# A change to a kernel

A Trainium2 kernel in Tile for eight cores. Each change is traced through the code before it is run; then its result is given, and at the end why.

## The inputs

From the reference program:

~~~python
kernel_name = 'mk_xattn_ffn_d2_seqx_r8_af16db'
~~~

The reference program's inputs, by name, type and shape, before any split over the cores:

~~~text
x: bfloat16 [32, 128, 128]
ctx_1024: bfloat16 [32, 128, 128]
mask_BxS2_fk1: bfloat16 [32, 128]
L0_xattn_Wq: bfloat16 [128, 128]
L0_xattn_bq: bfloat16 [128]
L0_xattn_Wk: bfloat16 [128, 128]
L0_xattn_bk: bfloat16 [128]
L0_xattn_Wv: bfloat16 [128, 128]
L0_xattn_bv: bfloat16 [128]
L0_xattn_Wo: bfloat16 [128, 128]
L0_xattn_bo: bfloat16 [128]
L0_ffn_gate_w: bfloat16 [32, 128]
L0_ffn_w1: bfloat16 [32, 128, 96]
L0_ffn_w3: bfloat16 [32, 128, 96]
L0_ffn_w2: bfloat16 [32, 96, 128]
L0_ffn_e_bias: bfloat16 [32]
L1_xattn_Wq: bfloat16 [128, 1024]
L1_xattn_Wk: bfloat16 [128, 1024]
L1_xattn_Wv: bfloat16 [128, 1024]
L1_xattn_Wo: bfloat16 [1024, 128]
L1_ffn_gate_w: bfloat16 [128, 8]
L1_ffn_w1: bfloat16 [8, 128, 64]
L1_ffn_w3: bfloat16 [8, 128, 64]
L1_ffn_w2: bfloat16 [8, 64, 128]
L1_ffn_ws1: bfloat16 [128, 128]
L1_ffn_ws3: bfloat16 [128, 128]
L1_ffn_ws2: bfloat16 [128, 128]
~~~

## The kernel

This version passes the check below.

~~~python
import concourse.bass as bass
import concourse.tile as tile
from concourse import mybir
F32 = mybir.dt.float32
BF = mybir.dt.bfloat16
HF = mybir.dt.float16
I32 = mybir.dt.int32
ACTF = mybir.ActivationFunctionType
ALU = mybir.AluOpType
AX = mybir.AxisListType
NB = 4
S = 128
D = 128
T = NB * S
H = 16
def input_shard_spec():
    c = ("core_a", "core_b", "hbm")
    return {
        "x": (c, None, None),
        "ctx_1024": (c, None, None),
        "mask_BxS2_fk1": (c, None),
    }
def bc(ap, axis, n):
    a = ap.unsqueeze(axis)
    shape = list(a.shape)
    shape[axis] = n
    return a.to_broadcast(shape)
def kernel(tc, ins, outs):
    nc = tc.nc
    out = outs[0]
    DV, AC, PO, PE = nc.vector, nc.scalar, nc.gpsimd, nc.tensor
    with tc.sbuf_pool(name="const", bufs=1) as cp, tc.sbuf_pool(name="work", bufs=2) as wk, \
            tc.psum_pool(name="pa", bufs=5) as pap, tc.psum_pool(name="pm", bufs=1) as pmp, \
            tc.psum_pool(name="py", bufs=1) as pyp:
        def pa():
            return pap.tile([128, 512], F32, name="a", tag="a")
        def pm(hf=0, dtype=F32):
            return pmp.tile([128, 512 if dtype == F32 else 1024], dtype, name="m%d" % hf, tag="m%d" % hf)
        def py():
            return pyp.tile([128, 512], F32, name="y", tag="y")
        ctx_sb = cp.tile([128, NB, D], BF, name="ctx_sb")
        x_sb = cp.tile([128, NB, D], BF, name="x_sb")
        w0n = cp.tile([128, 4, D], BF, name="w0n")
        gate0n = cp.tile([32, D], BF, name="gate0n")
        bqk = cp.tile([128, 3], BF, name="bqk")
        mask = cp.tile([128, NB], BF, name="mask")
        maskq = cp.tile([128, 2, 2], BF, name="maskq")
        bo_row = cp.tile([1, D], BF, name="bo_row")
        ebias = cp.tile([128, 32], BF, name="ebias")
        wq1 = cp.tile([128, 1024], BF, name="wq1")
        wk1 = cp.tile([128, 1024], BF, name="wk1")
        wv1 = cp.tile([128, 1024], BF, name="wv1")
        wo1 = cp.tile([128, 8, D], BF, name="wo1")
        f_w1 = cp.tile([128, 3072], BF, name="f_w1")
        f_w3 = cp.tile([128, 3072], BF, name="f_w3")
        f_w2 = cp.tile([128, 8, 3, D], BF, name="f_w2")
        g1 = cp.tile([128, 8], BF, name="g1")
        m_w1 = cp.tile([128, 640], BF, name="m_w1")
        m_w3 = cp.tile([128, 640], BF, name="m_w3")
        m_w2 = cp.tile([128, 5, D], BF, name="m_w2")
        SY, SC, GP = nc.sync, nc.scalar, nc.gpsimd
        ident = cp.tile([128, 128], BF, name="ident")
        identh = cp.tile([128, 128], HF, name="identh")
        ones = cp.tile([128, 128], BF, name="ones")
        nhalf = cp.tile([128, 2], F32, name="nhalf")
        DV.memset(ones[:], 1.0)
        SY.dma_start(out=ctx_sb[:], in_=ins["ctx_1024"][:, :, :].rearrange("b s d -> s b d"))
        SC.dma_start(out=x_sb[:].rearrange("p (h i) d -> p h (i d)", h=2),
                     in_=ins["x"][:, :, :].flatten_outer_dims().rearrange("(h p i) d -> p h (i d)", h=2, i=2))
        PO.affine_select(out=ident[:], in_=ones[:], pattern=[[-1, 128]], compare_op=ALU.is_equal,
                         fill=0.0, base=0, channel_multiplier=1)
        SY.dma_start(out=w0n[:, 1, :], in_=ins["L0_xattn_Wk"][:, :])
        SC.dma_start(out=w0n[:, 0, :], in_=ins["L0_xattn_Wq"][:, :])
        SY.dma_start(out=bqk[:, 1:2], in_=ins["L0_xattn_bk"][:].unsqueeze(1))
        SC.dma_start(out=bqk[:, 0:1], in_=ins["L0_xattn_bq"][:].unsqueeze(1))
        SY.dma_start(out=w0n[:, 2, :], in_=ins["L0_xattn_Wv"][:, :])
        SC.dma_start(out=w0n[:, 3, :], in_=ins["L0_xattn_Wo"][:, :])
        GP.dma_start(out=bqk[:, 2:3], in_=ins["L0_xattn_bv"][:].unsqueeze(1))
        GP.dma_start(out=bo_row[:], in_=ins["L0_xattn_bo"][:].unsqueeze(0))
        GP.dma_start(out=mask[:], in_=ins["mask_BxS2_fk1"][:, :].rearrange("b s -> s b"))
        GP.dma_start(out=maskq[:], in_=ins["mask_BxS2_fk1"][:, :].flatten().rearrange("(h p i) -> p h i", h=2, i=2))
        GP.dma_start(out=ebias[:], in_=ins["L0_ffn_e_bias"][:].partition_broadcast(128))
        SY.dma_start(out=gate0n[:], in_=ins["L0_ffn_gate_w"][:, :])
        SY.dma_start(out=wk1[:], in_=ins["L1_xattn_Wk"][:, :])
        SY.dma_start(out=wv1[:], in_=ins["L1_xattn_Wv"][:, :])
        DV.memset(nhalf[:], -0.5)
        DV.tensor_copy(identh[:], ident[:])
        jmask = cp.tile([128, 4], F32, name="jmask")
        DV.tensor_reduce(out=jmask[:], in_=ident[:].rearrange("p (i j e) -> p j i e", i=4, j=4, e=8),
                         axis=AX.XY, op=ALU.add)
        half = 16 * 96
        for c in range(2):
            for w, k in ((f_w1, "w1"), (f_w3, "w3")):
                SY.dma_start(out=w[:, c * half:(c + 1) * half].rearrange("h (e i) -> h e i", e=16),
                             in_=ins["L0_ffn_" + k][16 * c:16 * (c + 1), :, :].rearrange("e h i -> h e i"))
            SY.dma_start(out=f_w2[:, 4 * c:4 * c + 4, :, :],
                         in_=ins["L0_ffn_w2"][16 * c:16 * (c + 1), :, :].flatten_outer_dims().rearrange("(eh p ih) h -> p eh ih h", eh=4, ih=3))
        SY.dma_start(out=wq1[:], in_=ins["L1_xattn_Wq"][:, :])
        SY.dma_start(out=wo1[:], in_=ins["L1_xattn_Wo"][:, :].rearrange("(c p) d -> p c d", p=128))
        SY.dma_start(out=g1[:], in_=ins["L1_ffn_gate_w"][:, :])
        SY.dma_start(out=m_w1[:, 0:512].rearrange("p (e i) -> p e i", e=8), in_=ins["L1_ffn_w1"][:, :, :].rearrange("e d h -> d e h"))
        SY.dma_start(out=m_w3[:, 0:512].rearrange("p (e i) -> p e i", e=8), in_=ins["L1_ffn_w3"][:, :, :].rearrange("e d h -> d e h"))
        SY.dma_start(out=m_w2[:, 0:4, :], in_=ins["L1_ffn_w2"][:, :, :].flatten_outer_dims().rearrange("(c p) d -> p c d", p=128))
        SY.dma_start(out=m_w1[:, 512:640], in_=ins["L1_ffn_ws1"][:, :])
        SY.dma_start(out=m_w3[:, 512:640], in_=ins["L1_ffn_ws3"][:, :])
        SY.dma_start(out=m_w2[:, 4, :], in_=ins["L1_ffn_ws2"][:, :])
        def transpose(out_, in_, p=128):
            PE.transpose(out_, in_, (ident if in_.dtype == BF else identh)[0:p, 0:p])
        xb = cp.tile([128, NB, D], F32, name="xb")
        x1 = cp.tile([128, NB, D], F32, name="x1")
        x2 = cp.tile([128, NB, D], F32, name="x2")
        x3 = cp.tile([128, NB, D], F32, name="x3")
        xo = cp.tile([128, NB, D], BF, name="xo")
        recs = cp.tile([128, 2, NB, H], F32, name="recs")
        k1T = cp.tile([128, 8, T], HF, name="k1T")
        v1 = cp.tile([128, NB, 1024], HF, name="v1")
        maskf = cp.tile([128, NB], F32, name="maskf")
        maskqf = cp.tile([128, 2, 2], F32, name="maskqf")
        def two(t, hf):
            return t[:, 2 * hf:2 * hf + 2, :].rearrange("p a b -> p (a b)")
        def layernorm_T(src, hf, perm=False, masked=False, evac=None):
            st = wk.tile([128, 2, 6], F32, name="st", bufs=3)
            mv = wk.tile([128, 2, 2], F32, name="mv", bufs=3)
            rstd = wk.tile([128, 2], F32, name="rstd", bufs=3)
            xh = wk.tile([128, 2, D], HF, name="xh", bufs=3)
            for i in range(2):
                DV.bn_stats(st[:, i, :], src[:, 2 * hf + i, :])
            for i in range(2):
                DV.bn_aggr(mv[:, i, :], st[:, i, :])
            DV.tensor_scalar(rstd[:], mv[:, :, 1], 1e-5, None, op0=ALU.add)
            PO.tensor_tensor(rstd[:], rstd[:], nhalf[:], op=ALU.pow)
            if masked:
                DV.tensor_tensor(rstd[:], rstd[:], maskqf[:, hf, :], op=ALU.mult)
            for i in range(2):
                DV.tensor_scalar(xh[:, i, :], src[:, 2 * hf + i, :], mv[:, i, 0:1], rstd[:, i:i + 1],
                                 op0=ALU.subtract, op1=ALU.mult)
            tp = pm(hf, HF)
            for i in range(2):
                transpose(tp[:, i * 128:(i + 1) * 128], xh[:, i, :])
            xT = wk.tile([128, 256], HF, name="xT", bufs=6)
            if perm:
                DV.tensor_copy(xT[:].rearrange("d (b i p) -> d i b p", b=2, i=2), tp[:, 0:256].rearrange("d (i b p) -> d i b p", b=2, i=2))
            else:
                DV.tensor_copy(xT[:], tp[:, 0:256])
            return xT
        w0T = cp.tile([128, 4, D], BF, name="w0T")
        gate0T = cp.tile([128, 32], BF, name="gate0T")
        ctxT = cp.tile([128, T], BF, name="ctxT")
        kb = cp.tile([128, T], HF, name="kb")
        km = cp.tile([128, 4, T], HF, name="km")
        v0 = cp.tile([128, NB, H, 9], HF, name="v0")
        bqkf = cp.tile([128, 2], F32, name="bqkf")
        bvr = cp.tile([128, 128], BF, name="bvr")
        bias_t = cp.tile([128, 128], F32, name="bias_t")
        sel0 = cp.tile([32, 8, 128], HF, name="sel0")
        sel1 = cp.tile([8, 4, 128], HF, name="sel1")
        ctxm = cp.tile([128, NB, D], BF, name="ctxm")
        ctxmT = cp.tile([128, T], BF, name="ctxmT")
        def pa16(dtype):
            return pap.tile([128, 1024], dtype, name="a", tag="a")
        def prelude():
            t = pa16(BF)
            for b in range(NB):
                transpose(t[:, b * 128:(b + 1) * 128], ctx_sb[:, b, :])
            AC.copy(ctxT[:], t[:, 0:512])
            xa = layernorm_T(x_sb, 0, perm=True)
            t = pa16(BF)
            for i in (1, 0, 2, 3):
                transpose(t[:, i * 128:(i + 1) * 128], w0n[:, i, :])
            DV.tensor_copy(w0T[:, 0:2, :].rearrange("p a b -> p (a b)"), t[:, 0:256])
            DV.tensor_copy(bqkf[:], bqk[:, 0:2])
            AC.copy(w0T[:, 2:4, :].rearrange("p a b -> p (a b)"), t[:, 256:512])
            kp = pa()
            PE.matmul(kp[:], lhsT=w0T[:, 1, :], rhs=ctxT[:], start=True, stop=True)
            q = [None, None]
            for hf in range(2):
                c = slice(256 * hf, 256 * hf + 256)
                if hf == 0:
                    AC.activation(kb[:, c], kp[:, c], ACTF.Identity, bias=bqkf[:, 1:2])
                    q[0] = qproj0(0, xa)
                    PO.memset(v0[:, :, :, 8:9], 1.0)
                    t = pa()
                    for b in range(NB):
                        PE.matmul(t[:, b * 128:(b + 1) * 128], lhsT=ctxT[:, b * 128:(b + 1) * 128], rhs=w0T[:, 2, :], start=True, stop=True)
                    AC.copy(v0[:, :, :, 0:8], t[:].rearrange("p (b h d) -> p b h d", b=NB, h=H))
                else:
                    AC.activation(kb[:, c], kp[:, c], ACTF.Identity, bias=bqkf[:, 1:2])
                    xb_ = layernorm_T(x_sb, 1, perm=True)
                for j in range(4):
                    DV.tensor_scalar(km[:, j, c], kb[:, c], jmask[:, j:j + 1], None, op0=ALU.mult)
            q[1] = qproj0(1, xb_)
            return q
        def prep_late():
            PO.tensor_tensor(bvr[:], ones[:], bqk[:, 2:3].to_broadcast([128, 128]), op=ALU.mult)
            t = pa()
            PE.matmul(t[:, 0:128], lhsT=bvr[:], rhs=w0T[:, 3, :], start=True, stop=False)
            PE.matmul(t[:, 0:128], lhsT=ones[0:1, :], rhs=bo_row[:], start=False, stop=True)
            DV.tensor_copy(bias_t[:], t[:, 0:128])
            for hf in range(2):
                h = slice(2 * hf, 2 * hf + 2)
                PO.tensor_tensor(xb[:, h, :], x_sb[:, h, :], bc(bias_t[:], 1, 2), op=ALU.add)
        def prep_kv():
            PO.tensor_copy(maskf[:], mask[:])
            PO.tensor_copy(maskqf[:], maskq[:])
            PO.tensor_copy(sel0[:].rearrange("e a (l i) -> e (a l) i", l=4), bc(ident[0:32, 0:32], 2, 32))
            PO.tensor_copy(sel1[:].rearrange("e a (l i) -> e (a l) i", l=2), bc(ident[0:8, 0:8], 2, 64))
            for b in range(NB):
                DV.tensor_scalar(ctxm[:, b, :], ctx_sb[:, b, :], maskf[:, b:b + 1], None, op0=ALU.mult)
            t = pa16(BF)
            for b in range(NB):
                transpose(t[:, b * 128:(b + 1) * 128], ctxm[:, b, :])
            transpose(t[:, 512:544], gate0n[:], 32)
            DV.tensor_copy(gate0T[:], t[:, 512:544])
            DV.tensor_copy(ctxmT[:], t[:, 0:512])
        last_exp = [None, None]
        silu_done = [None]
        def order(ins_, dep):
            if dep is not None:
                tc.add_manual_dep(ins_.ins, dep.ins.name, mybir.DependencyInfo(mybir.DependencyClass.NoSync, mybir.DependencyReason.DATA), reason="order")
        def softmax_num(heads, nrow, scale, slow, dep, layer):
            res = []
            if not slow:
                scs = [pa() for _ in heads]
                for j in range(4):
                    for sc, hs in zip(scs, heads):
                        q, k = hs[j]
                        PE.matmul(sc[:, j * 128:(j + 1) * 128], lhsT=k, rhs=q, start=True, stop=True)
                for sc in scs:
                    pt = wk.tile([128, 512], BF, name="pt", bufs=16)
                    e = AC.activation(pt[:], sc[:], ACTF.Exp, scale=scale)
                    order(e, dep)
                    last_exp[layer] = e
                    res.append(pt)
                return res
            for hs in heads:
                sc = pa()
                for j in range(4):
                    q, k = hs[j]
                    PE.matmul(sc[:, j * 128:(j + 1) * 128], lhsT=q, rhs=k, start=True, stop=True)
                mx = wk.tile([128, 4], F32, name="mx")
                DV.tensor_reduce(out=mx[:], in_=sc[:].rearrange("p (j k) -> p j k", j=4), axis=AX.X, op=ALU.max)
                DV.tensor_scalar(mx[:], mx[:], -scale, None, op0=ALU.mult)
                pn = wk.tile([128, 512], BF, name="pn")
                for j in range(4):
                    AC.activation(pn[:, j * 128:(j + 1) * 128], sc[:, j * 128:(j + 1) * 128], ACTF.Exp, scale=scale, bias=mx[:, j:j + 1])
                tp = pm(0, BF)
                for j in range(4):
                    transpose(tp[:, j * 128:(j + 1) * 128], pn[:, j * 128:(j + 1) * 128])
                pt = wk.tile([128, 512], BF, name="pt", bufs=16)
                DV.tensor_copy(pt[:], tp[:, 0:512])
                res.append(pt)
            return res
        def qproj0(hf, xT):
            qp = pm(hf)
            PE.matmul(qp[:, 0:256], lhsT=w0T[:, 0, :], rhs=xT[:], start=True, stop=True)
            qT = wk.tile([128, 256], HF, name="qT")
            DV.tensor_scalar(qT[:], qp[:, 0:256], bqkf[:, 0:1], None, op0=ALU.add)
            return qT
        def scores0(b, qT, slow=False):
            bi = b % 2
            heads = []
            for i in range(4):
                r = slice(32 * i, 32 * i + 32)
                heads.append([(qT[r, bi * 128:(bi + 1) * 128], km[r, j, b * 128:(b + 1) * 128]) for j in range(4)])
            return softmax_num(heads, 32, float(8.0 ** -0.5), slow, None, 0)
        def av0(hf, pts):
            op = pm(hf)
            for bi in range(2):
                b = 2 * hf + bi
                for h in range(H):
                    c = (h % 4) * 128
                    o = bi * 144 + h * 9
                    PE.matmul(op[:, o:o + 9], lhsT=pts[bi][h // 4][:, c:c + 128], rhs=v0[:, b, h, :], start=True, stop=True)
            ov = op[:, 0:288].rearrange("p (h d) -> p h d", d=9)
            rec = recs[:, 0, 2 * hf:2 * hf + 2, :].rearrange("p b h -> p (b h)")
            DV.reciprocal(rec, ov[:, :, 8])
            on = wk.tile([128, 256], HF, name="on")
            DV.tensor_tensor(on[:].rearrange("p (h d) -> p h d", d=8), ov[:, :, 0:8], bc(rec, 2, 8), op=ALU.mult)
            tp = pm(hf, HF)
            for bi in range(2):
                transpose(tp[:, bi * 128:(bi + 1) * 128], on[:, bi * 128:(bi + 1) * 128])
            oT = wk.tile([128, 256], HF, name="oT")
            DV.tensor_copy(oT[:].rearrange("d (i b p) -> d b i p", b=2, i=2), tp[:, 0:256].rearrange("d (b i p) -> d b i p", b=2, i=2))
            yp = pm(hf)
            for i in range(2):
                PE.matmul(yp[:, i * 128:(i + 1) * 128], lhsT=oT[:, i * 128:(i + 1) * 128], rhs=w0T[:, 3, :], start=True, stop=True)
            DV.tensor_tensor(two(x1, hf), yp[:, 0:256], two(xb, hf), op=ALU.add)
        def kv1_k(cs):
            for c in cs:
                t = pa()
                PE.matmul(t[:], lhsT=wk1[:, c * 128:(c + 1) * 128], rhs=ctxmT[:], start=True, stop=True)
                AC.copy(k1T[:, c, :], t[:])
        def kv1_v(bs):
            for b in bs:
                for i in range(2):
                    t = pa()
                    PE.matmul(t[:], lhsT=ctxmT[:, b * 128:(b + 1) * 128], rhs=wv1[:, i * 512:(i + 1) * 512], start=True, stop=True)
                    AC.mul(v1[:, b, i * 512:(i + 1) * 512], t[:], maskf[:, b:b + 1])
        def sigmoid(zp, n, name):
            th = wk.tile([128, 2, n], F32, name="th" + name)
            a = wk.tile([128, 2, 2, n], F32, name="sa" + name)
            r = wk.tile([128, 2, n], F32, name="sr" + name)
            AC.activation(th[:], zp, ACTF.Tanh, scale=0.125)
            AC.activation(a[:, 0], th[:], ACTF.Square, scale=1.0, bias=1.0)
            AC.activation(a[:, 1], th[:], ACTF.Square, scale=-1.0, bias=1.0)
            DV.tensor_tensor(a[:], a[:], a[:], op=ALU.mult)
            DV.tensor_tensor(r[:], a[:, 0], a[:, 1], op=ALU.add)
            DV.reciprocal(r[:], r[:])
            DV.tensor_tensor(r[:], r[:], a[:, 0], op=ALU.mult)
            return r
        def topk_weights(s, biased, n, k, name, scale=1.0):
            m8 = wk.tile([128, 2, 8], F32, name="m8" + name)
            rp = wk.tile([128, 2, n], F32, name="rp" + name)
            for i in range(2):
                DV.max(m8[:, i, :], biased[:, i, :])
            DV.memset(m8[:, :, k:8], 1e30)
            for i in range(2):
                DV.match_replace(out=rp[:, i, :], in_to_replace=m8[:, i, :], in_values=biased[:, i, :], imm_value=-1e30)
            sel = wk.tile([128, 2, n], F32, name="sl" + name)
            DV.scalar_tensor_tensor(sel[:], rp[:], -1e30, s[:], op0=ALU.is_le, op1=ALU.mult)
            sm = wk.tile([128, 2], F32, name="sm" + name)
            DV.tensor_reduce(out=sm[:], in_=sel[:], axis=AX.X, op=ALU.add)
            DV.reciprocal(sm[:], sm[:])
            cw = wk.tile([128, 2, n], HF, name="cw" + name)
            DV.tensor_tensor(cw[:], sel[:], bc(sm[:], 2, n), op=ALU.mult)
            return cw
        def ffn0_route(hf):
            xT = layernorm_T(x1, hf)
            rp = pm(hf)
            for i in range(2):
                PE.matmul(rp[:, i * 32:i * 32 + 32], lhsT=xT[:, i * 128:(i + 1) * 128], rhs=gate0T[:], start=True, stop=True)
            s = sigmoid(rp[:, 0:64].rearrange("p (a n) -> p a n", a=2), 32, "a")
            bia = wk.tile([128, 2, 32], F32, name="bia")
            DV.tensor_tensor(bia[:], s[:], bc(ebias[:], 1, 2), op=ALU.add)
            cw = topk_weights(s, bia, 32, 4, "a")
            tp = pm(hf, HF)
            for i in range(2):
                transpose(tp[0:32, i * 128:(i + 1) * 128], cw[:, i, :])
            cT = wk.tile([32, 256], HF, name="cT")
            DV.tensor_copy(cT[:], tp[0:32, 0:256])
            return xT, cT
        def cb0(cT):
            cb = wk.tile([128, 8, 256], HF, name="cb")
            for g in range(4):
                t = pa()
                for a in range(2):
                    PE.matmul(t[:, a * 256:(a + 1) * 256], lhsT=sel0[:, 2 * g + a, :], rhs=cT[:], start=True, stop=True)
                AC.copy(cb[:, 2 * g:2 * g + 2, :].rearrange("p a b -> p (a b)"), t[:])
            return cb
        def ffn0(hf, xT, cb, dep):
            yp = py()
            first = True
            for grp in range(4):
                tt = wk.tile([128, 6, 256], HF, name="tt", bufs=3)
                at = wk.tile([128, 6, 256], HF, name="at", bufs=3)
                for pr in range(3):
                    g, u = pa(), pa()
                    for t, w in ((g, f_w1), (u, f_w3)):
                        for ii in range(2):
                            idx = grp * 6 + pr * 2 + ii
                            eh, ih = idx // 3, idx % 3
                            PE.matmul(t[:, ii * 256:(ii + 1) * 256], lhsT=w[:, eh * 384 + ih:eh * 384 + ih + 382:3], rhs=xT[:], start=True, stop=True)
                    sg = wk.tile([128, 512], HF, name="sg", bufs=4)
                    e = AC.activation(sg[:], g[:], ACTF.Silu)
                    order(e, dep)
                    silu_done[0] = e
                    DV.tensor_tensor(tt[:, 2 * pr:2 * pr + 2, :].rearrange("p a b -> p (a b)"), u[:], sg[:], op=ALU.mult)
                for k, eng in ((0, PO), (1, DV)):
                    eng.tensor_tensor(at[:, 3 * k:3 * k + 3, :], tt[:, 3 * k:3 * k + 3, :], bc(cb[:, 2 * grp + k, :], 1, 3), op=ALU.mult)
                for k in range(6):
                    idx = grp * 6 + k
                    for i in range(2):
                        PE.matmul(yp[:, i * 128:(i + 1) * 128], lhsT=at[:, k, i * 128:(i + 1) * 128],
                                  rhs=f_w2[:, idx // 3, idx % 3, :], start=first, stop=(idx == 23), skip_group_check=True)
                        first = False
                yield
            DV.tensor_tensor(two(x2, hf), yp[:, 0:256], two(x1, hf), op=ALU.add)
        def qproj1(hf, xT):
            qT = wk.tile([128, 8, 256], HF, name="q1T")
            for c in range(4):
                t = pa()
                for i in range(2):
                    PE.matmul(t[:, i * 256:(i + 1) * 256], lhsT=wq1[:, (2 * c + i) * 128:(2 * c + i + 1) * 128], rhs=xT[:], start=True, stop=True)
                o = qT[:, 2 * c:2 * c + 2, :].rearrange("p a b -> p (a b)")
                if c % 2:
                    AC.copy(o, t[:])
                else:
                    DV.tensor_copy(o, t[:])
            return qT
        def scores1(b, qT, dep, slow=False):
            bi = b % 2
            pl = []
            for g in range(2):
                heads = []
                for ii in range(2):
                    r = slice(64 * ii, 64 * ii + 64)
                    heads.append([(qT[r, 4 * g + j, bi * 128:(bi + 1) * 128], k1T[r, 4 * g + j, b * 128:(b + 1) * 128]) for j in range(4)])
                pl.append(softmax_num(heads, 64, 0.125, slow, dep, 1))
            return pl
        def av1(b, pl, oT, slow=False):
            hf, bi = b // 2, b % 2
            def pt(h):
                return pl[h // 8][h % 2][:, ((h % 8) // 2) * 128:((h % 8) // 2) * 128 + 128]
            dp = pm(hf)
            for h in range(H):
                PE.matmul(dp[:, h:h + 1], lhsT=pt(h), rhs=mask[:, b:b + 1], start=True, stop=True)
            rec = recs[:, 1, b, :]
            if slow:
                z = wk.tile([128, H], F32, name="dz")
                DV.tensor_scalar(z[:], dp[:, 0:16], 0.0, None, op0=ALU.is_equal)
                DV.tensor_tensor(z[:], z[:], dp[:, 0:16], op=ALU.add)
                DV.reciprocal(rec, z[:])
            else:
                DV.reciprocal(rec, dp[:, 0:16])
            ops = []
            for g in range(2):
                op = pa()
                for h in range(8 * g, 8 * g + 8):
                    PE.matmul(op[:, (h % 8) * 64:(h % 8 + 1) * 64], lhsT=pt(h), rhs=v1[:, b, h * 64:(h + 1) * 64], start=True, stop=True)
                ops.append(op)
            tp = pm(hf, HF)
            for g in range(2):
                on = wk.tile([128, 512], HF, name="on1", bufs=3)
                DV.tensor_tensor(on[:].rearrange("p (h d) -> p h d", h=8), ops[g][:].rearrange("p (h d) -> p h d", h=8),
                                 bc(rec[:, 8 * g:8 * g + 8], 2, 64), op=ALU.mult)
                for c in range(4):
                    transpose(tp[:, (4 * g + c) * 128:(4 * g + c + 1) * 128], on[:, c * 128:(c + 1) * 128])
            for g in range(2):
                i_ = tp[:, g * 512:(g + 1) * 512].rearrange("d (c i p) -> d c i p", c=4, i=2)
                o_ = oT[:, 4 * g:4 * g + 4, :].rearrange("d c (i b p) -> d c i b p", i=2, b=2)[:, :, :, bi, :]
                if g == 0:
                    DV.tensor_copy(o_, i_)
                else:
                    AC.copy(o_, i_)
        def oT1():
            return wk.tile([128, 8, 256], HF, name="oT1")
        def wo1_proj(hf, oT):
            yp = pm(hf)
            for i in range(2):
                for c in range(8):
                    PE.matmul(yp[:, i * 128:(i + 1) * 128], lhsT=oT[:, c, i * 128:(i + 1) * 128], rhs=wo1[:, c, :], start=(c == 0), stop=(c == 7))
            DV.tensor_tensor(two(x3, hf), yp[:, 0:256], two(x2, hf), op=ALU.add)
        def ffn1_route(hf, xT):
            rp = pm(hf)
            for i in range(2):
                PE.matmul(rp[:, i * 8:i * 8 + 8], lhsT=xT[:, i * 128:(i + 1) * 128], rhs=g1[:], start=True, stop=True)
            s = sigmoid(rp[:, 0:16].rearrange("p (a n) -> p a n", a=2), 8, "b")
            cw = topk_weights(s, s, 8, 2, "b")
            tp = pm(hf, HF)
            for i in range(2):
                transpose(tp[0:8, i * 128:(i + 1) * 128], cw[:, i, :])
            cT = wk.tile([8, 256], HF, name="cT1")
            DV.tensor_copy(cT[:], tp[0:8, 0:256])
            return cT
        def cb1(cT):
            cb = wk.tile([128, 4, 256], HF, name="cb1")
            for c in range(2):
                t = pa()
                for a in range(2):
                    PE.matmul(t[:, a * 256:(a + 1) * 256], lhsT=sel1[:, 2 * c + a, :], rhs=cT[:], start=True, stop=True)
                AC.copy(cb[:, 2 * c:2 * c + 2, :].rearrange("p a b -> p (a b)"), t[:])
            return cb
        def ffn1_gu(xT):
            tt = wk.tile([128, 5, 256], HF, name="t1")
            for lo, hi in ((4, 5), (0, 2), (2, 4)):
                n = hi - lo
                w = n * 256
                g, u = pa(), pa()
                for t, wt in ((g, m_w1), (u, m_w3)):
                    for k in range(n):
                        j = lo + k
                        PE.matmul(t[:, k * 256:(k + 1) * 256], lhsT=wt[:, j * 128:(j + 1) * 128], rhs=xT[:], start=True, stop=True)
                th = wk.tile([128, 512], F32, name="th1", bufs=3)
                gh = wk.tile([128, 512], HF, name="gh1", bufs=3)
                AC.activation(th[:, 0:w], g[:, 0:w], ACTF.Tanh, scale=0.5)
                DV.scalar_tensor_tensor(gh[:, 0:w], th[:, 0:w], 1.0, g[:, 0:w], op0=ALU.add, op1=ALU.mult)
                DV.scalar_tensor_tensor(tt[:, lo:hi, :].rearrange("p a b -> p (a b)"), gh[:, 0:w], 0.5, u[:, 0:w], op0=ALU.mult, op1=ALU.mult)
            return tt
        def ffn1_out(hf, tt, cb):
            yp = py()
            at = wk.tile([128, 4, 256], HF, name="a1")
            first = True
            for lo, hi in ((4, 5), (0, 2), (2, 4)):
                src = tt
                if lo < 4:
                    src = at
                    DV.tensor_tensor(at[:, lo:hi, :], tt[:, lo:hi, :], cb[:, lo:hi, :], op=ALU.mult)
                for k in range(lo, hi):
                    for i in range(2):
                        PE.matmul(yp[:, i * 128:(i + 1) * 128], lhsT=src[:, k, i * 128:(i + 1) * 128], rhs=m_w2[:, k, :],
                                  start=first, stop=(k == 3), skip_group_check=True)
                        first = False
            DV.tensor_tensor(two(xo, hf), yp[:, 0:256], two(x3, hf), op=ALU.add)
        q = prelude()
        pA = [scores0(0, q[0]), scores0(1, q[0])]
        prep_late()
        pB = [scores0(2, q[1]), scores0(3, q[1])]
        l0 = last_exp[0]
        av0(0, pA)
        prep_kv()
        rA = ffn0_route(0)
        av0(1, pB)
        kv1_k(range(4))
        rB = ffn0_route(1)
        kv1_k(range(4, 8))
        kv1_v(range(2))
        cA = cb0(rA[1])
        fA = ffn0(0, rA[0], cA, l0)
        next(fA)
        next(fA)
        cB = cb0(rB[1])
        for _ in fA:
            pass
        fB = ffn0(1, rB[0], cB, l0)
        xqA = layernorm_T(x2, 0, perm=True, masked=True)
        next(fB)
        qA = qproj1(0, xqA)
        kv1_v(range(2, 4))
        for _ in fB:
            pass
        sd = silu_done[0]
        pl0 = scores1(0, qA, sd)
        xqB = layernorm_T(x2, 1, perm=True, masked=True)
        oA, oB = oT1(), oT1()
        pl1 = scores1(1, qA, sd)
        av1(0, pl0, oA)
        qB = qproj1(1, xqB)
        av1(1, pl1, oA)
        pl2 = scores1(2, qB, sd)
        wo1_proj(0, oA)
        pl3 = scores1(3, qB, sd)
        xfA = layernorm_T(x3, 0)
        av1(2, pl2, oB)
        cTA = ffn1_route(0, xfA)
        av1(3, pl3, oB)
        tA = ffn1_gu(xfA)
        wo1_proj(1, oB)
        xfB = layernorm_T(x3, 1)
        cA = cb1(cTA)
        ffn1_out(0, tA, cA)
        cTB = ffn1_route(1, xfB)
        tB = ffn1_gu(xfB)
        cB = cb1(cTB)
        ffn1_out(1, tB, cB)
        rf = recs[:].rearrange("p l b h -> p (l b h)")
        ok1 = cp.tile([128, 2 * NB * H], F32, name="ok1")
        ok = cp.tile([128, 1], F32, name="ok")
        okb = cp.tile([128, 1], BF, name="okb")
        DV.tensor_scalar(ok1[:], rf, 1e20, None, op0=ALU.is_le)
        DV.scalar_tensor_tensor(ok1[:], rf, 1e-30, ok1[:], op0=ALU.is_ge, op1=ALU.mult)
        DV.tensor_reduce(out=ok[:], in_=ok1[:], axis=AX.X, op=ALU.min)
        DV.tensor_copy(okb[:], ok[:])
        t = pm()
        PE.matmul(t[0:1, 0:1], lhsT=okb[:], rhs=ones[:, 0:1], start=True, stop=True)
        flag = cp.tile([1, 1], I32, name="flag")
        DV.tensor_copy(flag[:], t[0:1, 0:1])
        good = nc.values_load(flag[0:1, 0:1], min_val=0, max_val=128)
        with tc.If(good < 128):
            for hf in range(2):
                q_ = qproj0(hf, layernorm_T(x_sb, hf, perm=True))
                av0(hf, [scores0(2 * hf + bi, q_, slow=True) for bi in range(2)])
                x_, c_ = ffn0_route(hf)
                for _ in ffn0(hf, x_, cb0(c_), None):
                    pass
                q_ = qproj1(hf, layernorm_T(x2, hf, perm=True, masked=True))
                o_ = oT1()
                for b in (2 * hf, 2 * hf + 1):
                    av1(b, scores1(b, q_, None, slow=True), o_, slow=True)
                wo1_proj(hf, o_)
                x_ = layernorm_T(x3, hf)
                c_ = ffn1_route(hf, x_)
                ffn1_out(hf, ffn1_gu(x_), cb1(c_))
        every = cp.tile([128, 8, NB * D], BF, name="every")
        with tc.collective(replica_groups=[list(range(8))], shared_outs=[every[:]], sems=1) as cc:
            (recv,) = cc.sems
            cc.remote_dma_broadcast_einops(every[:], xo[:].rearrange("p a b -> p (a b)"), remote_sem=recv, repeat="R p f -> S p R f")
            cc.wait_inc(recv, 16, acquire=[every[:]])
        nc.sync.dma_start(out=out[:, :, :].flatten_outer_dims().rearrange("(r h p i) d -> p r h (i d)", r=8, h=2, i=2),
                          in_=every[:].rearrange("p r (h e) -> p r h e", h=2))
~~~

## The check

Each version is built for the chip and then run in the instruction-level simulator with its race detector on. The run must end, and the outputs must be finite and agree with the reference within bounds. A version can fail by a data race, a semaphore race, a deadlock, NaN or inf, wrong values, a read of memory that it has not written, or a refusal by the build. The simulator fills memory that was never written with NaN and refuses most reads of bytes that still belong to an earlier tile. Tile gives a tile its slot at its first write; tiles of one tag take their slots in the order in which the code first writes them, while other ready work may be reordered; a deadlock over slots is found when the kernel is built.

## Change 1, to the kernel above

~~~diff
--- before.py
+++ after.py
@@ -75,12 +75,12 @@
         SC.dma_start(out=bqk[:, 0:1], in_=ins["L0_xattn_bq"][:].unsqueeze(1))
         SY.dma_start(out=w0n[:, 2, :], in_=ins["L0_xattn_Wv"][:, :])
         SC.dma_start(out=w0n[:, 3, :], in_=ins["L0_xattn_Wo"][:, :])
-        GP.dma_start(out=bqk[:, 2:3], in_=ins["L0_xattn_bv"][:].unsqueeze(1))
-        GP.dma_start(out=bo_row[:], in_=ins["L0_xattn_bo"][:].unsqueeze(0))
-        GP.dma_start(out=mask[:], in_=ins["mask_BxS2_fk1"][:, :].rearrange("b s -> s b"))
-        GP.dma_start(out=maskq[:], in_=ins["mask_BxS2_fk1"][:, :].flatten().rearrange("(h p i) -> p h i", h=2, i=2))
-        GP.dma_start(out=ebias[:], in_=ins["L0_ffn_e_bias"][:].partition_broadcast(128))
+        SY.dma_start(out=mask[:], in_=ins["mask_BxS2_fk1"][:, :].rearrange("b s -> s b"))
+        SY.dma_start(out=bqk[:, 2:3], in_=ins["L0_xattn_bv"][:].unsqueeze(1))
+        SY.dma_start(out=bo_row[:], in_=ins["L0_xattn_bo"][:].unsqueeze(0))
         SY.dma_start(out=gate0n[:], in_=ins["L0_ffn_gate_w"][:, :])
+        SY.dma_start(out=ebias[:], in_=ins["L0_ffn_e_bias"][:].partition_broadcast(128))
+        SY.dma_start(out=maskq[:], in_=ins["mask_BxS2_fk1"][:, :].flatten().rearrange("(h p i) -> p h i", h=2, i=2))
         SY.dma_start(out=wk1[:], in_=ins["L1_xattn_Wk"][:, :])
         SY.dma_start(out=wv1[:], in_=ins["L1_xattn_Wv"][:, :])
         DV.memset(nhalf[:], -0.5)
@@ -93,6 +93,7 @@
             for w, k in ((f_w1, "w1"), (f_w3, "w3")):
                 SY.dma_start(out=w[:, c * half:(c + 1) * half].rearrange("h (e i) -> h e i", e=16),
                              in_=ins["L0_ffn_" + k][16 * c:16 * (c + 1), :, :].rearrange("e h i -> h e i"))
+        for c in range(2):
             SY.dma_start(out=f_w2[:, 4 * c:4 * c + 4, :, :],
                          in_=ins["L0_ffn_w2"][16 * c:16 * (c + 1), :, :].flatten_outer_dims().rearrange("(eh p ih) h -> p eh ih h", eh=4, ih=3))
         SY.dma_start(out=wq1[:], in_=ins["L1_xattn_Wq"][:, :])
@@ -171,7 +172,9 @@
             DV.tensor_copy(bqkf[:], bqk[:, 0:2])
             AC.copy(w0T[:, 2:4, :].rearrange("p a b -> p (a b)"), t[:, 256:512])
             kp = pa()
-            PE.matmul(kp[:], lhsT=w0T[:, 1, :], rhs=ctxT[:], start=True, stop=True)
+            for hf in range(2):
+                c = slice(256 * hf, 256 * hf + 256)
+                PE.matmul(kp[:, c], lhsT=w0T[:, 1, :], rhs=ctxT[:, c], start=True, stop=True)
             q = [None, None]
             for hf in range(2):
                 c = slice(256 * hf, 256 * hf + 256)
@@ -204,14 +207,15 @@
             PO.tensor_copy(maskqf[:], maskq[:])
             PO.tensor_copy(sel0[:].rearrange("e a (l i) -> e (a l) i", l=4), bc(ident[0:32, 0:32], 2, 32))
             PO.tensor_copy(sel1[:].rearrange("e a (l i) -> e (a l) i", l=2), bc(ident[0:8, 0:8], 2, 64))
-            for b in range(NB):
-                DV.tensor_scalar(ctxm[:, b, :], ctx_sb[:, b, :], maskf[:, b:b + 1], None, op0=ALU.mult)
+            PO.tensor_tensor(ctxm[:], ctx_sb[:], bc(mask[:], 2, D), op=ALU.mult)
             t = pa16(BF)
             for b in range(NB):
                 transpose(t[:, b * 128:(b + 1) * 128], ctxm[:, b, :])
             transpose(t[:, 512:544], gate0n[:], 32)
             DV.tensor_copy(gate0T[:], t[:, 512:544])
             DV.tensor_copy(ctxmT[:], t[:, 0:512])
+        tiny = cp.tile([128, 1], F32, name="tiny")
+        PO.memset(tiny[:], 0.0)
         last_exp = [None, None]
         silu_done = [None]
         def order(ins_, dep):
@@ -263,14 +267,12 @@
                 r = slice(32 * i, 32 * i + 32)
                 heads.append([(qT[r, bi * 128:(bi + 1) * 128], km[r, j, b * 128:(b + 1) * 128]) for j in range(4)])
             return softmax_num(heads, 32, float(8.0 ** -0.5), slow, None, 0)
-        def av0(hf, pts):
-            op = pm(hf)
-            for bi in range(2):
-                b = 2 * hf + bi
-                for h in range(H):
-                    c = (h % 4) * 128
-                    o = bi * 144 + h * 9
-                    PE.matmul(op[:, o:o + 9], lhsT=pts[bi][h // 4][:, c:c + 128], rhs=v0[:, b, h, :], start=True, stop=True)
+        def av0(op, b, pts):
+            for h in range(H):
+                c = (h % 4) * 128
+                o = (b % 2) * 144 + h * 9
+                PE.matmul(op[:, o:o + 9], lhsT=pts[h // 4][:, c:c + 128], rhs=v0[:, b, h, :], start=True, stop=True)
+        def fin0(hf, op):
             ov = op[:, 0:288].rearrange("p (h d) -> p h d", d=9)
             rec = recs[:, 0, 2 * hf:2 * hf + 2, :].rearrange("p b h -> p (b h)")
             DV.reciprocal(rec, ov[:, :, 8])
@@ -324,8 +326,7 @@
             cw = wk.tile([128, 2, n], HF, name="cw" + name)
             DV.tensor_tensor(cw[:], sel[:], bc(sm[:], 2, n), op=ALU.mult)
             return cw
-        def ffn0_route(hf):
-            xT = layernorm_T(x1, hf)
+        def ffn0_route(hf, xT):
             rp = pm(hf)
             for i in range(2):
                 PE.matmul(rp[:, i * 32:i * 32 + 32], lhsT=xT[:, i * 128:(i + 1) * 128], rhs=gate0T[:], start=True, stop=True)
@@ -338,7 +339,7 @@
                 transpose(tp[0:32, i * 128:(i + 1) * 128], cw[:, i, :])
             cT = wk.tile([32, 256], HF, name="cT")
             DV.tensor_copy(cT[:], tp[0:32, 0:256])
-            return xT, cT
+            return cT
         def cb0(cT):
             cb = wk.tile([128, 8, 256], HF, name="cb")
             for g in range(4):
@@ -347,34 +348,36 @@
                     PE.matmul(t[:, a * 256:(a + 1) * 256], lhsT=sel0[:, 2 * g + a, :], rhs=cT[:], start=True, stop=True)
                 AC.copy(cb[:, 2 * g:2 * g + 2, :].rearrange("p a b -> p (a b)"), t[:])
             return cb
-        def ffn0(hf, xT, cb, dep):
-            yp = py()
-            first = True
-            for grp in range(4):
-                tt = wk.tile([128, 6, 256], HF, name="tt", bufs=3)
-                at = wk.tile([128, 6, 256], HF, name="at", bufs=3)
-                for pr in range(3):
-                    g, u = pa(), pa()
-                    for t, w in ((g, f_w1), (u, f_w3)):
-                        for ii in range(2):
-                            idx = grp * 6 + pr * 2 + ii
-                            eh, ih = idx // 3, idx % 3
-                            PE.matmul(t[:, ii * 256:(ii + 1) * 256], lhsT=w[:, eh * 384 + ih:eh * 384 + ih + 382:3], rhs=xT[:], start=True, stop=True)
-                    sg = wk.tile([128, 512], HF, name="sg", bufs=4)
-                    e = AC.activation(sg[:], g[:], ACTF.Silu)
-                    order(e, dep)
-                    silu_done[0] = e
-                    DV.tensor_tensor(tt[:, 2 * pr:2 * pr + 2, :].rearrange("p a b -> p (a b)"), u[:], sg[:], op=ALU.mult)
-                for k, eng in ((0, PO), (1, DV)):
-                    eng.tensor_tensor(at[:, 3 * k:3 * k + 3, :], tt[:, 3 * k:3 * k + 3, :], bc(cb[:, 2 * grp + k, :], 1, 3), op=ALU.mult)
-                for k in range(6):
-                    idx = grp * 6 + k
-                    for i in range(2):
-                        PE.matmul(yp[:, i * 128:(i + 1) * 128], lhsT=at[:, k, i * 128:(i + 1) * 128],
-                                  rhs=f_w2[:, idx // 3, idx % 3, :], start=first, stop=(idx == 23), skip_group_check=True)
-                        first = False
-                yield
+        def ffn0_gu(grp, xT, dep):
+            tt = wk.tile([128, 6, 256], HF, name="tt", bufs=6)
+            for pr in range(3):
+                g, u = pa(), pa()
+                for t, w in ((g, f_w1), (u, f_w3)):
+                    for ii in range(2):
+                        idx = grp * 6 + pr * 2 + ii
+                        eh, ih = idx // 3, idx % 3
+                        PE.matmul(t[:, ii * 256:(ii + 1) * 256], lhsT=w[:, eh * 384 + ih:eh * 384 + ih + 382:3], rhs=xT[:], start=True, stop=True)
+                sg = wk.tile([128, 512], HF, name="sg", bufs=4)
+                e = AC.activation(sg[:], g[:], ACTF.Silu)
+                order(e, dep)
+                silu_done[0] = e
+                DV.tensor_tensor(tt[:, 2 * pr:2 * pr + 2, :].rearrange("p a b -> p (a b)"), u[:], sg[:], op=ALU.mult)
+            return tt
+        def ffn0_out(hf, grp, yp, tt, cb, engs=None):
+            at = wk.tile([128, 6, 256], HF, name="at", bufs=4)
+            for k, eng in enumerate(engs or (PO, DV)):
+                eng.tensor_tensor(at[:, 3 * k:3 * k + 3, :], tt[:, 3 * k:3 * k + 3, :], bc(cb[:, 2 * grp + k, :], 1, 3), op=ALU.mult)
+            for k in range(6):
+                idx = grp * 6 + k
+                for i in range(2):
+                    PE.matmul(yp[:, i * 128:(i + 1) * 128], lhsT=at[:, k, i * 128:(i + 1) * 128],
+                              rhs=f_w2[:, idx // 3, idx % 3, :], start=(idx == 0 and i == 0), stop=(idx == 23), skip_group_check=True)
+        def ffn0_fin(hf, yp):
             DV.tensor_tensor(two(x2, hf), yp[:, 0:256], two(x1, hf), op=ALU.add)
+        def table(func, dep):
+            e = AC.activation(tiny[:], tiny[:], func)
+            order(e, dep)
+            return e
         def qproj1(hf, xT):
             qT = wk.tile([128, 8, 256], HF, name="q1T")
             for c in range(4):
@@ -444,8 +447,9 @@
             rp = pm(hf)
             for i in range(2):
                 PE.matmul(rp[:, i * 8:i * 8 + 8], lhsT=xT[:, i * 128:(i + 1) * 128], rhs=g1[:], start=True, stop=True)
-            s = sigmoid(rp[:, 0:16].rearrange("p (a n) -> p a n", a=2), 8, "b")
-            cw = topk_weights(s, s, 8, 2, "b")
+            z = rp[:, 0:16].rearrange("p (a n) -> p a n", a=2)
+            s = sigmoid(z, 8, "b")
+            cw = topk_weights(s, z, 8, 2, "b")
             tp = pm(hf, HF)
             for i in range(2):
                 transpose(tp[0:8, i * 128:(i + 1) * 128], cw[:, i, :])
@@ -492,38 +496,55 @@
                         first = False
             DV.tensor_tensor(two(xo, hf), yp[:, 0:256], two(x3, hf), op=ALU.add)
         q = prelude()
-        pA = [scores0(0, q[0]), scores0(1, q[0])]
+        p0 = scores0(0, q[0])
+        p1 = scores0(1, q[0])
         prep_late()
-        pB = [scores0(2, q[1]), scores0(3, q[1])]
-        l0 = last_exp[0]
-        av0(0, pA)
+        oA = pm(0)
+        av0(oA, 0, p0)
+        p2 = scores0(2, q[1])
+        av0(oA, 1, p1)
+        fin0(0, oA)
+        xA = layernorm_T(x1, 0)
+        p3 = scores0(3, q[1])
         prep_kv()
-        rA = ffn0_route(0)
-        av0(1, pB)
-        kv1_k(range(4))
-        rB = ffn0_route(1)
-        kv1_k(range(4, 8))
+        oB = pm(1)
+        av0(oB, 2, p2)
+        cTA = ffn0_route(0, xA)
+        av0(oB, 3, p3)
+        fin0(1, oB)
+        xB = layernorm_T(x1, 1)
+        kv1_k(range(8))
+        l0 = table(ACTF.Silu, last_exp[0])
+        tA = [ffn0_gu(0, xA, l0)]
+        cTB = ffn0_route(1, xB)
+        cbA = cb0(cTA)
+        tA.append(ffn0_gu(1, xA, l0))
+        yA = py()
+        ffn0_out(0, 0, yA, tA[0], cbA)
+        tA.append(ffn0_gu(2, xA, l0))
+        ffn0_out(0, 1, yA, tA[1], cbA)
+        tA.append(ffn0_gu(3, xA, l0))
+        ffn0_out(0, 2, yA, tA[2], cbA)
+        cbB = cb0(cTB)
+        tB = [ffn0_gu(0, xB, l0)]
+        ffn0_out(0, 3, yA, tA[3], cbA)
+        ffn0_fin(0, yA)
+        xqA = layernorm_T(x2, 0, perm=True, masked=True)
+        yB = py()
+        for g in range(1, 4):
+            tB.append(ffn0_gu(g, xB, l0))
+            ffn0_out(1, g - 1, yB, tB[g - 1], cbB)
+        sd = table(ACTF.Exp, silu_done[0])
+        qA = qproj1(0, xqA)
         kv1_v(range(2))
-        cA = cb0(rA[1])
-        fA = ffn0(0, rA[0], cA, l0)
-        next(fA)
-        next(fA)
-        cB = cb0(rB[1])
-        for _ in fA:
-            pass
-        fB = ffn0(1, rB[0], cB, l0)
-        xqA = layernorm_T(x2, 0, perm=True, masked=True)
-        next(fB)
-        qA = qproj1(0, xqA)
-        kv1_v(range(2, 4))
-        for _ in fB:
-            pass
-        sd = silu_done[0]
+        ffn0_out(1, 3, yB, tB[3], cbB)
         pl0 = scores1(0, qA, sd)
+        ffn0_fin(1, yB)
         xqB = layernorm_T(x2, 1, perm=True, masked=True)
         oA, oB = oT1(), oT1()
         pl1 = scores1(1, qA, sd)
         av1(0, pl0, oA)
+        kv1_v(range(2, 4))
         qB = qproj1(1, xqB)
         av1(1, pl1, oA)
         pl2 = scores1(2, qB, sd)
@@ -558,10 +579,16 @@
         with tc.If(good < 128):
             for hf in range(2):
                 q_ = qproj0(hf, layernorm_T(x_sb, hf, perm=True))
-                av0(hf, [scores0(2 * hf + bi, q_, slow=True) for bi in range(2)])
-                x_, c_ = ffn0_route(hf)
-                for _ in ffn0(hf, x_, cb0(c_), None):
-                    pass
+                o_ = pm(hf)
+                for b in (2 * hf, 2 * hf + 1):
+                    av0(o_, b, scores0(b, q_, slow=True))
+                fin0(hf, o_)
+                x_ = layernorm_T(x1, hf)
+                c_ = cb0(ffn0_route(hf, x_))
+                y_ = py()
+                for g in range(4):
+                    ffn0_out(hf, g, y_, ffn0_gu(g, x_, None), c_)
+                ffn0_fin(hf, y_)
                 q_ = qproj1(hf, layernorm_T(x2, hf, perm=True, masked=True))
                 o_ = oT1()
                 for b in (2 * hf, 2 * hf + 1):
~~~

### Trace

1. The diff, hunk by hunk.
 - Loads: `mask`, `bqk[:, 2:3]`, `bo_row`, `ebias` and `maskq` move from the GP queue to SY; the `f_w2` loads get their own loop.
 - `prelude`: the `kp` matmul is split into two 256-column halves of one bank.
 - `prep_kv`: `ctxm` comes from one PO multiply with `mask`; a new [128,1] tile `tiny` is zeroed.
 - `av0` is split into `av0(op, b, pts)` and `fin0(hf, op)`; the caller now makes `op` (tag m0 or m1).
 - `ffn0_route` takes `xT` and returns only `cT`.
 - `ffn0` becomes `ffn0_gu`, `ffn0_out`, `ffn0_fin`; tag `tt` goes from 3 to 6 slots, `at` from 3 to 4. `table` is new.
 - `ffn1_route` passes the PSUM logits `z` to `topk_weights`.
 - The main sequence is reordered.
 - The `tc.If` fallback is rewritten around the split `av0`.

2. Loads. Does any reader lose its producer? The destinations and sources are the same; only queue and order differ. `bqk[:, 2:3]` is read in `prep_late`, `mask` in `prep_kv`, `ebias` in `ffn0_route`, all after the loads in the code, and Tile's tracked dependencies supply the waits. The `f_w2` loop still covers indices 0..3 and 4..7. Closed.

3. `kp`. Columns 0..255 and 256..511 are each written with `start=True, stop=True`. The second start clears the written-bits of the whole 2 KiB bank, as the Trainium skill's PSUM page states, but not data, and nothing accumulates onto the first half afterwards. Both halves keep their values.

4. `ctxm`. `PO.tensor_tensor(ctxm[:], ctx_sb[:], bc(mask[:], 2, D), op=ALU.mult)`: the mask [128,4] becomes [128,4,1], broadcast to [128,4,128], matching both other shapes. All operands are in SBUF, so GpSimd may touch them. `maskf` is still written by `PO.tensor_copy(maskf[:], mask[:])` for `kv1_v`. `tiny` is zeroed before `table` runs in place on it: 0 through Silu gives 0, and Exp then gives 1. Finite.

5. `topk_weights(s, z, 8, 2, "b")`. `DV.max` and `DV.match_replace` each take one PSUM tensor, `z`; `m8` is in SBUF. That respects the limit of one PSUM tensor input. Sigmoid is increasing, so the top two agree. `rp` in `ffn1_route` is last read by `match_replace`; only then must `tp = pm(hf, HF)` take the slot, and `tp` needs nothing that waits for itself. No cycle there.

6. Space. `tt` grows by 3 × 3072 = 9216 bytes and `at` by 3072, 12288 in all. Const tiles come to about 84,000 bytes (the largest: `k1T`, `v1`, `every` at 8192 each, and 18432 for the FFN weights). Work tiles come to about 119,000, with `tt` 18432, `pt` 16384 and `at` 12288. About 203,000 of about 212,800 leaves near 10,000 bytes. PSUM stays 5+2+1 = 8 banks.

7. Main sequence, tag m0 (one slot). `oA = pm(0)` is first written by `av0(oA, 0, p0)`. Before `fin0(0, oA)` comes `scores0(2, q[1])`, which is not slow and uses only tag `a`; `av0(oA, 1, p1)` then completes the tile. Its last reader is the multiply into `on`, after which `tp = pm(hf, HF)` can take the slot. For m1, between `av0(oB, 2, p2)` and `av0(oB, 3, p3)` stands `ffn0_route(0, xA)`, whose PSUM tiles are `pm(0)`. Tag m1 is untouched there. No cycle on the fast path.

8. FFN pipeline. `tt` live at most: tA[1..3] and tB[0] around `cbB`, within 6 slots. `at` is consumed in the same `ffn0_out`. `yA` is read by `ffn0_fin(0, yA)` before `yB` is first written, in `ffn0_out(1, 0, ...)`. Only idx 0, i 0 carries `start`; the i = 1 columns then find clear bits and overwrite. The order edges run last Exp, `l0`, Silus, `sd`, layer-1 Exps, forward only.

9. Fallback, hf = 0. Can the split `av0` share m0 with the slow scores? The lines are:
 `o_ = pm(hf)`
 `for b in (2 * hf, 2 * hf + 1):`
 `av0(o_, b, scores0(b, q_, slow=True))`.
 The slow branch of `softmax_num` holds `tp = pm(0, BF)`, always tag m0, bufs=1.
 - b = 0: `scores0` runs first as the argument. Four `tp` tiles, one per `hs`, each written by four transposes and freed by `DV.tensor_copy(pt[:], tp[:, 0:512])`. `o_` holds no slot yet, since a slot is given at first write.
 - `av0(o_, 0, ...)` writes columns 0..143 of `o_`, which takes the only m0 slot.
 - b = 1: `scores0(1, q_, slow=True)` needs m0 for its first `tp`. `o_` still has accessors ahead: `av0(o_, 1, ...)` writes columns 144..287, and `fin0(0, o_)` reads `op[:, 0:288]`. The slot is not free until those finish.
 - `av0(o_, 1, ...)` needs the `pt` tiles of b = 1, which are copies of that `tp`.

10. Is there a way round the cycle? Could the b = 1 `tp` go before `o_`? First writes of one tag keep code order, and `o_` is first written at b = 0. Could another slot serve? `pmp` has bufs=1 and m1 is a different tag. The old `av0` called `pm(hf)` inside itself after the list of both score sets was built, so it never held m0 across a `tp`. The cycle stands: `tp` waits for the release of `o_`, whose release waits for `pt`, which waits for `tp`.

11. Does the `tc.If` hide it? Its body is scheduled whether or not the branch is taken at run time, so `good` being 128 does not help. For hf = 1, `o_` sits in m1 while `tp` sits in m0, which would be fine, but hf = 0 comes first. The rest of the fallback (`cb0`, `py`, `ffn0_gu` one group at a time) holds no such pair.

12. Weighing. The loads, the split `kp`, the PSUM logits and the fast path all close. The one fault is the single m0 slot held by `o_` between b = 0 and b = 1 in the fallback while `tp` of b = 1 needs it. It does not depend on data or schedule and should appear at build time as a slot deadlock.

Verdict before the run: it deadlocks (chance of passing: 4 in 100).

### Result

The version deadlocked.

~~~text
concourse.bass_interp.DeadlockException: Deadlock detected!
Tile m0_1818 (needed by I-1819, InstMatmult from kernel.py::109) is waiting for a slot of tag 'm0' (without tag= or offset=, a tile's tag is its name) of pool 'pm' (bufs=1); all of that tag's slots are held by m0_1708.
Tile pn_1853 (needed by I-1854, InstActivation from kernel.py::249) is waiting for a slot of tag 'pn' (without tag= or offset=, a tile's tag is its name) of pool 'work' (bufs=2); all of that tag's slots are held by pn_1813, pn_1833.
If the tiles on a line above must be live at the same time, raise bufs= for their tag or give some of them another tag.
Core 0, ins I-1820, InstMatmult from kernel.py::109 deadlocked waiting for instruction I-1819, InstMatmult from kernel.py::109 to start in instruction I-1820
Core 0, ins I-1821, InstMatmult from kernel.py::109 deadlocked waiting for instruction I-1820, InstMatmult from kernel.py::109 to start in instruction I-1821
Core 0, ins I-1824, InstTensorCopy from kernel.py::254 deadlocked waiting for instruction I-1822, InstMatmult from kernel.py::109 to complete in instruction I-1824
Core 0, ins I-1824, InstTensorCopy from kernel.py::254 deadlocked waiting for instruction I-1819, InstMatmult from kernel.py::109 to complete in instruction I-1824
Core 0, ins I-1824, InstTensorCopy from kernel.py::254 deadlocked waiting for instruction I-1820, InstMatmult 
~~~

## Trying a fix

Step 9 found it: holder m0_1708 is `o_`, and waiting m0_1818 is the slow `tp` at b = 1. The pn_1853 line follows: pn_1813 and pn_1833 await that transpose chain. Both slow score sets must precede the first write of `o_`; hf = 0 alone is at fault.

~~~diff
--- before.py
+++ after.py
@@ -580,7 +580,8 @@
             for hf in range(2):
                 q_ = qproj0(hf, layernorm_T(x_sb, hf, perm=True))
+                p_ = [scores0(2 * hf + bi, q_, slow=True) for bi in range(2)]
                 o_ = pm(hf)
-                for b in (2 * hf, 2 * hf + 1):
-                    av0(o_, b, scores0(b, q_, slow=True))
+                for bi in range(2):
+                    av0(o_, 2 * hf + bi, p_[bi])
                 fin0(hf, o_)
                 x_ = layernorm_T(x1, hf)
~~~

All eight `tp` tiles of a half are now written and copied out before `o_` takes its slot, which is the order of the passing kernel. Eight `pt` tiles live together fit in 16 slots, and no tile or byte is added. The split between `av0` and `fin0` stays. The remaining risk is a fault elsewhere in the reordered fast path, such as the PSUM logits or a race, that the deadlock hid. Chance of passing: 88 in 100.

The patched version passed the check.

The patched version passed the build and the simulator, though it was not run on a chip, so the fault is cured for the check. It gives up only the interleaving of `av0` with the second batch's slow scores in the fallback, an order that the kernel before the change did not have either. The split into `av0` and `fin0` and the reordered fast path stay. The other hunks passed together; none was tested alone.

## Why change 1 failed

The rule that decides it is Tile's: a tile takes its slot at its first write and keeps it until its last access. With one slot, a tile that is filled in parts must not stay open across work that writes another tile of its tag and whose result a later part of the open tile needs. Before the change, `av0(hf, [...])` had both slow score lists built as its argument, before its own `op = pm(hf)` was written, so no `tp` was ever asked for while `op` was open.

On a chip. The build stops while the instructions are being ordered, so no program exists and nothing reaches a chip.

The trace in hindsight. Steps 9 and 10 decided it: they name the tag, the holder, the waiter and the loop through `pt`. Step 11 is borne out, since the build stopped over a branch that it had only to schedule. Step 8 has one false count, which did not matter: `ffn0_out(0, 1, ...)` and `ffn0_out(0, 2, ...)` stand before `cbB` in the code, so only `tA[3]` and `tB[0]` are live around it, and in code order never more than two `tt` tiles; its conclusion, within 6 slots, holds. Step 6 gives only approximate sums; the patched version was built, so the space suffices. That version leaves the new loads, the split `kp`, the PSUM logits and the fast-path order of steps 2 to 8 unchanged, and in the simulator those doubts are closed.

To carry over. When a function that allocated its PSUM tile after its inputs is split so that the tile stays open across a loop, check whether anything called inside the loop takes the same single-slot tag and must finish before a later part of the tile can be written, in the fallback arm as well.
